# A change to a kernel

A Trainium2 kernel in Tile. Each change is traced through the code before it is run; then its result is given, and at the end why.

## The inputs

The reference program's inputs, by name, type and shape:

~~~text
L0_attn_x: float32 [16, 256, 256]
L0_attn_wq_codes: float32 [256, 2048]
L0_attn_wq_scales: float32 [8, 2048]
L0_attn_bq: float32 [2048]
L0_attn_wk_codes: float32 [256, 2048]
L0_attn_wk_scales: float32 [8, 2048]
L0_attn_bk: float32 [2048]
L0_attn_wv_codes: float32 [256, 2048]
L0_attn_wv_scales: float32 [8, 2048]
L0_attn_bv: float32 [2048]
L0_attn_wo_codes: float32 [2048, 256]
L0_attn_wo_scales: float32 [64, 256]
L0_attn_bo: float32 [256]
L0_ffn_gate_weight: float32 [64, 256]
L0_ffn_Wg: float32 [64, 176, 256]
L0_ffn_Wu: float32 [64, 176, 256]
L0_ffn_Wd: float32 [64, 256, 176]
L0_ffn_Sg: float32 [352, 256]
L0_ffn_Su: float32 [352, 256]
L0_ffn_Sd: float32 [256, 352]
~~~

## The kernel

This version passes the check below. Lines that stand in the diff are not repeated here, as marked.

~~~python
import math
from contextlib import ExitStack
import concourse.bass as bass
import concourse.tile as tile
from concourse import mybir
from concourse._compat import with_exitstack
from concourse.masks import make_identity, make_upper_triangular
F32 = mybir.dt.float32
F32R = mybir.dt.float32r
I32 = mybir.dt.int32
U32 = mybir.dt.uint32
AF = mybir.ActivationFunctionType
ALU = mybir.AluOpType
AX = mybir.AxisListType
PSUM = bass.MemoryType.PSUM
P = 128
B, S, D = 16, 256, 256
NH, HD = 16, 128
FEAT = NH * HD
T = B * S
NC = T // P
DC = D // P
QB = 32
HPG = 4
NPC = NH // HPG
E, M, CAP, K = 64, 176, 96, 6
NG, TG, GS = 8, 3, 8
MH = M // 2
MS = 352
EPS = 1e-5
SC = 1.0 / math.sqrt(HD)
FLOOR = -87.3
# ... lines 33 to 38 stand in the diff
def block_kernel(ctx, tc, x, wq, sq, wk, sk, wv, sv, wo, so, bqk, bv, bo, gateT, wg, wu, wd, sgT, suT, sdT, out):
    nc = tc.nc
    x_v = x.rearrange("(c p) d -> p c d", p=P)
    out_v = out.rearrange("(c p) d -> p c d", p=P)
# ... lines 43 to 54 stand in the diff
    nc.vector.memset(eps_t, EPS)
    make_identity(nc, ident)
    def layer_stats(pool, src, n, tag):
        st = pool.tile([P, n, 6], F32, tag=f"{tag}st", name=f"{tag}st")
        mv = pool.tile([P, n, 2], F32, tag=f"{tag}mv", name=f"{tag}mv")
        for c in range(n):
            nc.vector.bn_stats(st[:, c, :], src[:, c, :])
            nc.vector.bn_aggr(mv[:, c, :], st[:, c, :])
        sd = pool.tile([P, n], F32, tag=f"{tag}sd", name=f"{tag}sd")
        rs = pool.tile([P, n], F32, tag=f"{tag}rs", name=f"{tag}rs")
        nc.scalar.activation(sd, mv[:, :, 1], AF.Sqrt, bias=eps_t)
        nc.vector.reciprocal(rs, sd)
        return mv, rs
    def attention(split):
        wt = F32R if split else F32
        nm_ = "a" if split else "b"
        ph1 = ExitStack()
        wp = ph1.enter_context(tc.tile_pool(name="wp" + nm_, bufs=1))
        cp = ph1.enter_context(tc.tile_pool(name="cp" + nm_, bufs=1))
        at = ph1.enter_context(tc.tile_pool(name="at" + nm_, bufs=2))
        ps = ph1.enter_context(tc.tile_pool(name="ps" + nm_, bufs=2, space=PSUM))
        tri = cp.tile([P, P], F32, name="tri")
        make_upper_triangular(nc, tri, diag=False)
        ones = cp.tile([P, P], F32, name="ones")
        nc.vector.memset(ones, 1.0)
        iota = cp.tile([P, E], F32, name="iota")
# ... lines 81 to 86 stand in the diff
        run = cp.tile([P, E], F32, name="run")
        nc.vector.memset(run, 0.0)
        stage = ExitStack()
# ... lines 90 to 99 stand in the diff
        nc.sync.dma_start(bqk_t, bqk)
        bv_t = cp.tile([P, NH], F32, name="bv_t")
        nc.sync.dma_start(bv_t, bv)
        FW = HPG * HD
        wqs, wks, wvs, wos = [], [], [], []
        if split:
            bits = cp.tile([P, FW], I32, name="bits")
            nc.vector.memset(bits, 0)
        def load_piece(w, codes, scale_rows, f, nm):
            c = wk2.tile([P, f], F32, tag="codes", name=f"c{nm}") if split else w
            nc.sync.dma_start(c, codes)
            s = wk2.tile([P, f], F32, tag="scale", name=f"s{nm}")
            for q in range(P // QB):
                nc.sync.dma_start(s[q * QB : (q + 1) * QB], scale_rows[q].partition_broadcast(QB))
            nc.vector.tensor_mul(w, c, s)
            if split:
                nc.vector.tensor_tensor(bits[:, 0:f], bits[:, 0:f], c.bitcast(I32), ALU.bitwise_or)
        def load_w(codes, scales, lst, nm, j):
            w = wp.tile([P, DC, FW], wt, tag=f"{nm}{j}", name=f"{nm}{j}")
            cols = slice(j * FW, (j + 1) * FW)
            for c in range(DC):
                load_piece(
                    w[:, c, :], codes[c * P : (c + 1) * P, cols],
                    [scales[c * (P // QB) + q, cols] for q in range(P // QB)], FW, f"{nm}{j}_{c}",
                )
            lst.append(w)
        def load_wo(j):
            w = wp.tile([P, HPG, D], wt, tag=f"wo{j}", name=f"wo{j}")
            for k in range(HPG):
                h = j * HPG + k
                load_piece(
                    w[:, k, :], wo[h * P : (h + 1) * P, :],
                    [so[h * (P // QB) + q, :] for q in range(P // QB)], D, f"wo{h}",
                )
            wos.append(w)
        for j in range(NPC):
            load_w(wq, sq, wqs, "wq", j)
            load_w(wk, sk, wks, "wk", j)
            load_w(wv, sv, wvs, "wv", j)
        for c in range(4, NC, 4):
# ... lines 140 to 145 stand in the diff
        nc.sync.dma_start(bo_t, bo.partition_broadcast(P))
        gate_t = cp.tile([P, DC, E], F32, name="gate_t")
        nc.sync.dma_start(gate_t, gateT.rearrange("(c p) e -> p c e", p=P))
        if split:
            sc_bits = cp.tile([P, 4, P], I32, name="sc_bits")
            for i, sv_ in enumerate((sq, sk, sv, so)):
                nc.sync.dma_start(sc_bits[:, i, :].bitcast(F32), sv_.rearrange("a b -> (a b)").rearrange("(p f) -> p f", p=P))
        def parts_of(pool, shape, tag, name, bufs):
            if not split:
                return [pool.tile(shape, F32, tag=tag, name=name, bufs=bufs)]
            return [pool.tile(shape, F32R, tag=f"{tag}{i}", name=f"{name}_{i}", bufs=bufs) for i in range(2)]
        stats = {}
        def in_stats(c0, n):
            mv, rs = layer_stats(cp, xs[:, c0 : c0 + n, :], n, f"in{c0}")
            for c in range(n):
                stats[c0 + c] = (mv[:, c, 0:1], rs[:, c : c + 1])
        xnT = {}
        def norm_in(b):
            xn = at.tile([P, 2, D], F32, tag="xn", name=f"xn{b}")
            for c in range(2):
                mean, rstd = stats[2 * b + c]
                nc.vector.tensor_scalar(xn[:, c, :], xs[:, 2 * b + c, :], mean, rstd, ALU.subtract, ALU.mult)
            pt = ps.tile([P, DC, S], F32, tag="misc", name=f"xnp{b}")
            for dc in range(DC):
                for c in range(2):
                    nc.tensor.transpose(pt[:, dc, c * P : (c + 1) * P], xn[:, c, dc * P : (dc + 1) * P], ident)
            xnT[b] = parts_of(at, [P, DC, S], "xnT", f"xnT{b}", 2)
            nc.scalar.copy(xnT[b][0], pt)
            if split:
                nc.vector.tensor_tensor(xnT[b][1], pt, xnT[b][0].bitcast(F32), ALU.subtract)
        vs = {}
        def project_v(b, j, c):
            if c == 0:
                vs[b, j] = at.tile([P, 2, FW], F32, tag="v", name=f"v{b}_{j}", bufs=2)
            pv = ps.tile([P, FW], F32, tag="misc", name=f"pv{b}_{j}_{c}")
            terms = [(x, dc) for dc in range(DC) for x in xnT[b]]
            for i, (x, dc) in enumerate(terms):
                nc.tensor.matmul(
                    pv, lhsT=x[:, dc, c * P : (c + 1) * P], rhs=wvs[j][:, dc, :],
                    start=i == 0, stop=i == len(terms) - 1,
                )
            nc.scalar.copy(vs[b, j][:, c, :], pv)
        qks, pexp, pT, oT = {}, {}, {}, {}
        def project_qk(b, h):
            j, o = h // HPG, (h % HPG) * HD
            pq = ps.tile([P, 2, S], F32, tag="qk", name=f"pq{b}_{h}")
            for m, w in enumerate((wqs[j], wks[j])):
                terms = [(x, dc) for dc in range(DC) for x in xnT[b]]
                for i, (x, dc) in enumerate(terms):
                    nc.tensor.matmul(
                        pq[:, m, :], lhsT=w[:, dc, o : o + HD], rhs=x[:, dc, :],
                        start=i == 0, stop=i == len(terms) - 1,
                    )
            qk = at.tile([P, 2, S], F32, tag="qk", name=f"qk{b}_{h}", bufs=3)
            nc.vector.tensor_tensor(qk, pq, bqk_t[:, h, :].unsqueeze(2).to_broadcast([P, 2, S]), ALU.add)
            qks[b, h] = qk
        def scores(b, h):
            qk = qks.pop((b, h))
            sc = ps.tile([P, 2, S], F32, tag="sc", name=f"sc{b}_{h}")
            for c in range(2):
                nc.tensor.matmul(sc[:, c, :], lhsT=qk[:, 0, c * P : (c + 1) * P], rhs=qk[:, 1, :], start=True, stop=True)
            nm = at.tile([P, 2], F32, tag="nm", name=f"nm{b}_{h}")
            nc.vector.tensor_reduce(nm, sc, AX.X, ALU.max, negate=True)
            nms = at.tile([P, 2], F32, tag="nms", name=f"nms{b}_{h}")
            nc.vector.tensor_scalar_mul(nms, nm, SC)
            pe = at.tile([P, 2, S], F32, tag="pe", name=f"pe{b}_{h}", bufs=3)
            ssum = at.tile([P, 2], F32, tag="ssum", name=f"ssum{b}_{h}")
            for c in range(2):
                nc.scalar.activation(
                    pe[:, c, :], sc[:, c, :], AF.Exp, bias=nms[:, c : c + 1], scale=SC, accum_out=ssum[:, c : c + 1]
                )
            rs = at.tile([P, 2], F32, tag="rsum", name=f"rsum{b}_{h}")
            nc.vector.reciprocal(rs, ssum)
            for c in range(2):
                nc.vector.tensor_scalar_mul(pe[:, c, :], pe[:, c, :], rs[:, c : c + 1])
            pexp[b, h] = pe
        def turn(b, h):
            pe = pexp.pop((b, h))
            pt = ps.tile([P, 2, S], F32, tag="pt", name=f"pt{b}_{h}", bufs=1)
            for kc in range(2):
                for c in range(2):
                    nc.tensor.transpose(pt[:, kc, c * P : (c + 1) * P], pe[:, c, kc * P : (kc + 1) * P], ident)
            pT[b, h] = at.tile([P, 2, S], F32, tag="pT", name=f"pT{b}_{h}")
            nc.scalar.copy(pT[b, h], pt)
        def weigh(b, h):
            if h == 0:
                oT[b] = parts_of(at, [P, NH, S], "oT", f"oT{b}", 1)
            t = pT.pop((b, h))
            v, o = vs[b, h // HPG], (h % HPG) * HD
            po = ps.tile([P, S], F32, tag="o", name=f"po{b}_{h}", bufs=1)
            for kc in range(2):
                nc.tensor.matmul(po, lhsT=v[:, kc, o : o + HD], rhs=t[:, kc, :], start=kc == 0, stop=kc == 1)
            nc.vector.tensor_scalar_add(oT[b][0][:, h, :], po, bv_t[:, h : h + 1])
            if split:
                nc.vector.scalar_tensor_tensor(
                    oT[b][1][:, h, :], po, bv_t[:, h : h + 1], oT[b][0][:, h, :].bitcast(F32), ALU.add, ALU.subtract
                )
        att = {}
        def project_out(b):
            g = b // 2
            if b % 2 == 0:
                att[g] = at.tile([P, CG, D], F32, tag="att", name=f"att{g}", bufs=1)
            o = oT.pop(b)
            for c in range(2):
                pp = ps.tile([P, D], F32, tag="misc", name=f"pp{b}_{c}")
                terms = [(x, h) for h in range(NH) for x in o]
                for i, (x, h) in enumerate(terms):
                    nc.tensor.matmul(
                        pp, lhsT=x[:, h, c * P : (c + 1) * P], rhs=wos[h // HPG][:, h % HPG, :],
                        start=i == 0, stop=i == len(terms) - 1,
                    )
                nc.vector.tensor_tensor(att[g][:, (b % 2) * 2 + c, :], pp, bo_t, ALU.add)
        def route(g):
            c0 = g * CG
            a = att.pop(g)
            mv, rs = layer_stats(at, a, CG, "n2")
            for c in range(CG):
                nc.vector.tensor_scalar(a[:, c, :], a[:, c, :], mv[:, c, 0:1], rs[:, c : c + 1], ALU.subtract, ALU.mult)
# ... lines 264 to 274 stand in the diff
                pt = ps.tile([P, CG * P], F32, tag="misc", name=f"hp{g}_{dc}")
                for c in range(CG):
                    nc.tensor.transpose(pt[:, c * P : (c + 1) * P], h[:, c, dc * P : (dc + 1) * P], ident)
                nc.scalar.copy(hT[:, dc, :], pt)
            nc.sync.dma_start(hT_d[:, g], hT)
            yield
            pl = ps.tile([P, CG, E], F32, tag="misc", name=f"pl{g}")
            for c in range(CG):
                for dc in range(DC):
                    nc.tensor.matmul(
                        pl[:, c, :], lhsT=hT[:, dc, c * P : (c + 1) * P], rhs=gate_t[:, dc, :],
                        start=dc == 0, stop=dc == DC - 1,
                    )
            mx = rt.tile([P, CG], F32, tag="mx", name=f"mx{g}")
            nc.vector.tensor_reduce(mx, pl, AX.X, ALU.max)
            z = rt.tile([P, CG, E], F32, tag="z", name=f"z{g}")
            nc.vector.tensor_tensor(z, pl, mx.unsqueeze(2).to_broadcast([P, CG, E]), ALU.subtract)
            ez = rt.tile([P, CG, E], F32, tag="ez", name=f"ez{g}")
            nc.scalar.activation(ez, z, AF.Exp)
            zs = rt.tile([P, CG], F32, tag="zs", name=f"zs{g}")
            nc.vector.tensor_reduce(zs, ez, AX.X, ALU.add)
            zr = rt.tile([P, CG], F32, tag="zr", name=f"zr{g}")
            nc.vector.reciprocal(zr, zs)
            yield
            gm = rt.tile([P, CG, NG], F32, tag="gm", name=f"gm{g}")
            nc.vector.tensor_reduce(gm, z.rearrange("p c (g s) -> p c g s", s=GS), AX.X, ALU.max)
            gv = rt.tile([P, CG, 8], F32, tag="gv", name=f"gv{g}")
            gi = rt.tile([P, CG, 8], U32, tag="gi", name=f"gi{g}")
            for c in range(CG):
                nc.vector.max(gv[:, c, :], gm[:, c, :])
                nc.vector.max_index(gi[:, c, :], gv[:, c, :], gm[:, c, :])
            gf = rt.tile([P, CG, TG], F32, tag="gf", name=f"gf{g}")
            nc.vector.tensor_copy(gf, gi[:, :, 0:TG])
            go = rt.tile([P, CG, TG, NG], F32, tag="go", name=f"go{g}")
            nc.vector.tensor_tensor(
                go, iota[:, 0:NG].unsqueeze(1).unsqueeze(1).to_broadcast([P, CG, TG, NG]),
                gf.unsqueeze(3).to_broadcast([P, CG, TG, NG]), ALU.is_equal,
            )
            gk = rt.tile([P, CG, NG], F32, tag="gk", name=f"gk{g}")
            nc.vector.tensor_reduce(gk, go.rearrange("p c k g -> p c g k"), AX.X, ALU.add)
            gb = rt.tile([P, CG, NG], F32, tag="gb", name=f"gb{g}")
            nc.vector.tensor_scalar(gb, gk, -FLOOR, FLOOR, ALU.mult, ALU.add)
            key = rt.tile([P, CG, E], F32, tag="key", name=f"key{g}")
            key4 = key.rearrange("p c (g s) -> p (c g) s", s=GS)
            nc.vector.scalar_tensor_tensor(
                key4, z.rearrange("p c (g s) -> p (c g) s", s=GS), FLOOR,
                gk.rearrange("p c g -> p (c g)").unsqueeze(2).to_broadcast([P, CG * NG, GS]), ALU.max, ALU.mult,
            )
            nc.vector.tensor_tensor(
                key4, key4, gb.rearrange("p c g -> p (c g)").unsqueeze(2).to_broadcast([P, CG * NG, GS]), ALU.add
            )
            yield
            kv = rt.tile([P, CG, 8], F32, tag="kv", name=f"kv{g}")
            ki = rt.tile([P, CG, 8], U32, tag="ki", name=f"ki{g}")
            for c in range(CG):
                nc.vector.max(kv[:, c, :], key[:, c, :])
# ... lines 331 to 339 stand in the diff
                kf.unsqueeze(2).to_broadcast([P, CG * K, E]), ALU.is_equal,
            )
            yield
            mk = rt.tile([P, CG, E], F32, tag="mk", name=f"mk{g}")
            nc.vector.tensor_reduce(mk, oh.rearrange("p (c k) e -> p c e k", k=K), AX.X, ALU.add)
            pp = ps.tile([P, CG, E], F32, tag="misc", name=f"pos{g}")
            for c in range(CG):
                nc.tensor.matmul(pp[:, c, :], lhsT=ones, rhs=run, start=True, stop=False)
# ... lines 348 to 356 stand in the diff
            pk = rt.tile([P, CG * K], F32, tag="pk", name=f"pk{g}")
            nc.vector.tensor_reduce(pk, oh, AX.X, ALU.add)
            pc = rt.tile([P, CG * K], F32, tag="pc", name=f"pc{g}")
# ... lines 360 to 366 stand in the diff
            si = rt.tile([P, CG * K], I32, tag="si", name=f"si{g}", bufs=2)
            nc.vector.tensor_copy(si, ov)
            for c in range(CG):
                for k in range(K):
                    ins = nc.gpsimd.indirect_dma_start(
                        out=buf_d[:, :],
                        out_offset=bass.IndirectOffsetOnAxis(ap=si[:, c * K + k : c * K + k + 1], axis=0),
                        in_=h[:, c, :], in_offset=None,
                        bounds_check=E * CAP - 1, oob_is_err=False,
# ... lines 376 to 381 stand in the diff
            project_v(0, 0, c)
        steps = [(b, h) for b in range(B) for h in range(NH)]
        n = len(steps)
        routing = []
        for i in range(n + 4):
            if i < n:
                b, h = steps[i]
                if i == 8:
                    in_stats(4, NC - 4)
                if h == 10 and b + 1 < B:
                    norm_in(b + 1)
                project_qk(b, h)
            if 1 <= i <= n:
                scores(*steps[i - 1])
            if i < n and i % 2 == 0 and i + HPG < n:
                bb, hh = steps[i + HPG]
                project_v(bb, hh // HPG, (i % HPG) // 2)
            if 2 <= i <= n + 1:
                turn(*steps[i - 2])
            if i >= 4 and i % NH == 3:
                bb = i // NH - 1
                project_out(bb)
                if bb % 2 == 1:
                    routing.append(route(bb // 2))
            if 3 <= i <= n + 2:
                weigh(*steps[i - 3])
            if routing and next(routing[0], 0) == 0:
                routing.pop(0)
        for r in routing:
            for _ in r:
                pass
        flag = None
        if split:
            nc.vector.tensor_scalar(bits, bits, LOW, None, ALU.bitwise_and)
            nc.vector.tensor_scalar(sc_bits, sc_bits, MANT, None, ALU.bitwise_and)
            f2 = cp.tile([P, 2], F32, name="f2")
            nc.vector.tensor_reduce(f2[:, 0:1], bits, AX.X, ALU.max)
            nc.vector.tensor_reduce(f2[:, 1:2], sc_bits.rearrange("p a b -> p (a b)"), AX.X, ALU.max)
            f1 = cp.tile([P, 1], F32, name="f1")
            nc.vector.tensor_reduce(f1, f2, AX.X, ALU.max)
            pf = ps.tile([1, P], F32, tag="misc", name="pf")
            nc.tensor.transpose(pf, f1, ident)
            ff = cp.tile([1, 1], F32, name="ff")
            nc.vector.tensor_reduce(ff, pf, AX.X, ALU.max)
            flag = keep.tile([1, 1], I32, name="flag")
# ... lines 427 to 566 stand in the diff
    from concourse.bass_utils import run_bass_kernel_spmd
    a = {k: np.asarray(v) for k, v in inputs.items()}
    A, F = "L0_attn_", "L0_ffn_"
    def experts_in(w):
        return w.reshape(E, M, DC, P).transpose(3, 0, 2, 1)
    arrays = {
        "x": a[A + "x"].reshape(T, D),
        "wq": a[A + "wq_codes"], "sq": a[A + "wq_scales"],
        "wk": a[A + "wk_codes"], "sk": a[A + "wk_scales"],
        "wv": a[A + "wv_codes"], "sv": a[A + "wv_scales"],
        "wo": a[A + "wo_codes"], "so": a[A + "wo_scales"],
        "bqk": np.stack([a[A + "bq"].reshape(NH, HD).T, a[A + "bk"].reshape(NH, HD).T], axis=2),
        "bv": a[A + "bv"].reshape(NH, HD).T,
        "bo": a[A + "bo"],
        "gateT": a[F + "gate_weight"].T,
        "wg": experts_in(a[F + "Wg"]),
        "wu": experts_in(a[F + "Wu"]),
        "wd": a[F + "Wd"].reshape(E, D, 2, MH).transpose(3, 0, 2, 1),
        "sgT": a[F + "Sg"].T, "suT": a[F + "Su"].T, "sdT": a[F + "Sd"].T,
    }
    arrays = {k: np.ascontiguousarray(v) for k, v in arrays.items()}
    nc = bacc.Bacc("TRN2", target_bir_lowering=False, num_devices=1)
    args = [
        nc.dram_tensor(k, v.shape, mybir.dt.from_np(v.dtype), kind="ExternalInput").ap() for k, v in arrays.items()
    ]
    args.append(nc.dram_tensor("out", (T, D), F32, kind="ExternalOutput").ap())
    with tile.TileContext(nc) as tc:
        block_kernel(tc, *args)
    r = run_bass_kernel_spmd(nc, [arrays], core_ids=[0])
    return r.results[0]["out"].reshape(B, S, D)
~~~

## The check

Each version is built for the chip and then run in the instruction-level simulator with its race detector on. The run must end, and the outputs must be finite and agree with the reference within bounds. A version can fail by a data race, a semaphore race, a deadlock, NaN or inf, wrong values, a read of memory that it has not written, or a refusal by the build. The simulator fills memory that was never written with NaN and refuses most reads of bytes that still belong to an earlier tile. Tile gives a tile its slot at its first write; tiles of one tag take their slots in the order in which the code first writes them, while other ready work may be reordered; a deadlock over slots is found when the kernel is built.

## Change 1, to the kernel above

~~~diff
--- before.py
+++ after.py
@@ -33,6 +33,9 @@
 EG = 4
 CG = 4
 MS_CH = [(0, 128), (128, 128), (256, 96)]
+RW = D + 16
+ME, MW = D + 1, D + 1 + K
+SG0 = NC // CG // 2
 LOW = 0xFFF
 MANT = 0x7FFFFF
 @with_exitstack
@@ -43,12 +46,11 @@
     dram = ctx.enter_context(tc.tile_pool(name="dram", bufs=1, space=bass.MemoryType.DRAM))
     h_d = dram.tile([T, D], F32, name="h_d")
     hT_d = dram.tile([P, NC // CG, DC, CG * P], F32, name="hT_d")
-    buf_d = dram.tile([E * CAP, D], F32, name="buf_d")
-    eo_d = dram.tile([E * CAP, D], F32, name="eo_d")
+    ovT_d = dram.tile([E, T], F32, name="ovT_d")
+    buf_d = dram.tile([E * CAP, RW], F32, name="buf_d")
+    y_ds = [dram.tile([T + CAP, D], F32, name=f"y{i}_d") for i in range(2)]
     keep = ctx.enter_context(tc.tile_pool(name="keep", bufs=1))
     xs = keep.tile([P, NC, D], F32, name="xs")
-    slots = keep.tile([P, NC, K], I32, name="slots")
-    topw = keep.tile([P, NC, 8], F32, name="topw")
     lastt = keep.tile([P, E], F32, name="lastt")
     ident = keep.tile([P, P], F32, name="ident")
     eps_t = keep.tile([P, 1], F32, name="eps_t")
@@ -81,6 +83,8 @@
         nc.gpsimd.iota(iota, [[1, E]], base=0, channel_multiplier=0, allow_small_or_imprecise_dtypes=True)
         tokid = cp.tile([P, NC], F32, name="tokid")
         nc.gpsimd.iota(tokid, [[P, NC]], base=0, channel_multiplier=1, allow_small_or_imprecise_dtypes=True)
+        toki = cp.tile([P, NC], I32, name="toki")
+        nc.gpsimd.iota(toki, [[P, NC]], base=0, channel_multiplier=1)
         far = cp.tile([P, 1], F32, name="far")
         nc.gpsimd.iota(far, [[0, 1]], base=8192, channel_multiplier=8192, allow_small_or_imprecise_dtypes=True)
         nc.vector.memset(lastt, 0.0)
@@ -90,10 +94,10 @@
         wk2 = stage.enter_context(tc.tile_pool(name="wk2" + nm_, bufs=2))
         zero = wk2.tile([P, 1024], F32, name="zero", bufs=1)
         nc.gpsimd.memset(zero, 0.0)
-        nc.gpsimd.dma_start(
-            buf_d.rearrange("(p r s) d -> p r (s d)", p=P, s=4),
-            zero.unsqueeze(1).to_broadcast([P, E * CAP // (P * 4), 1024]),
-        )
+        empty = wk2.tile([CAP, RW], F32, name="empty", bufs=1)
+        nc.gpsimd.memset(empty, 0.0)
+        nc.gpsimd.iota(empty[:, D : D + 1].bitcast(I32), [[0, 1]], base=T, channel_multiplier=1)
+        nc.gpsimd.memset(empty[:, ME : ME + K], -1.0)
         for c in range(0, 4, 2):
             nc.sync.dma_start(xs[:, c : c + 2, :], x_v[:, c : c + 2, :])
         bqk_t = cp.tile([P, NH, 2], F32, name="bqk_t")
@@ -140,6 +144,14 @@
             nc.sync.dma_start(xs[:, c : c + 4, :], x_v[:, c : c + 4, :])
         for j in range(NPC):
             load_wo(j)
+        nc.sync.dma_start(buf_d.rearrange("(e c) d -> c e d", c=CAP), empty.unsqueeze(1).to_broadcast([CAP, E, RW]))
+        for i, y_d in enumerate(y_ds):
+            r0 = (0 if i else SG0) * CG * P
+            n = (T - r0) // (P * 4)
+            nc.sync.dma_start(
+                y_d[r0:T].rearrange("(p r s) d -> p r (s d)", p=P, s=4), zero.unsqueeze(1).to_broadcast([P, n, 1024])
+            )
+            nc.sync.dma_start(y_d[T : T + CAP], zero[0:CAP, 0:D])
         stage.close()
         rt = ph1.enter_context(tc.tile_pool(name="rt" + nm_, bufs=1, reuse_waits="tile"))
         bo_t = cp.tile([P, D], F32, name="bo_t")
@@ -264,11 +276,12 @@
             x1 = xs[:, c0 : c0 + CG, :]
             nc.vector.tensor_add(x1, x1, a)
             yield
-            h = rt.tile([P, CG, D], F32, tag="h", name=f"h{g}", bufs=2)
+            h = rt.tile([P, CG, RW], F32, tag="h", name=f"h{g}", bufs=2)
             mv, rs = layer_stats(at, x1, CG, "n3")
             for c in range(CG):
-                nc.vector.tensor_scalar(h[:, c, :], x1[:, c, :], mv[:, c, 0:1], rs[:, c : c + 1], ALU.subtract, ALU.mult)
-            nc.sync.dma_start(h_d.rearrange("(c p) d -> p c d", p=P)[:, c0 : c0 + CG, :], h)
+                nc.vector.tensor_scalar(h[:, c, 0:D], x1[:, c, :], mv[:, c, 0:1], rs[:, c : c + 1], ALU.subtract, ALU.mult)
+            nc.sync.dma_start(h_d.rearrange("(c p) d -> p c d", p=P)[:, c0 : c0 + CG, :], h[:, :, 0:D])
+            nc.vector.tensor_copy(h[:, :, D].bitcast(I32), toki[:, c0 : c0 + CG])
             yield
             hT = rt.tile([P, DC, CG * P], F32, tag="hT", name=f"hT{g}")
             for dc in range(DC):
@@ -331,9 +344,12 @@
                 nc.vector.max_index(ki[:, c, :], kv[:, c, :], key[:, c, :])
             ek = rt.tile([P, CG, 8], F32, tag="ek", name=f"ek{g}")
             nc.scalar.activation(ek, kv, AF.Exp)
-            nc.vector.tensor_tensor(topw[:, c0 : c0 + CG, :], ek, zr.unsqueeze(2).to_broadcast([P, CG, 8]), ALU.mult)
+            nc.vector.tensor_tensor(
+                h[:, :, MW : MW + K], ek[:, :, 0:K], zr.unsqueeze(2).to_broadcast([P, CG, K]), ALU.mult
+            )
             kf = rt.tile([P, CG * K], F32, tag="kf", name=f"kf{g}")
             nc.vector.tensor_copy(kf.rearrange("p (c k) -> p c k", k=K), ki[:, :, 0:K])
+            nc.vector.tensor_copy(h[:, :, ME : ME + K], ki[:, :, 0:K])
             oh = rt.tile([P, CG * K, E], F32, tag="oh", name=f"oh{g}")
             nc.vector.tensor_tensor(
                 oh, iota.unsqueeze(1).to_broadcast([P, CG * K, E]),
@@ -348,9 +364,9 @@
                 nc.tensor.matmul(pp[:, c, :], lhsT=tri, rhs=mk[:, c, :], start=False, stop=True)
                 nc.vector.tensor_add(run, run, mk[:, c, :])
             for c in range(CG):
-                lt = rt.tile([P, E], F32, tag="lt", name=f"lt{g}_{c}", bufs=2)
-                nc.vector.tensor_scalar_mul(lt, mk[:, c, :], tokid[:, c0 + c : c0 + c + 1])
-                nc.vector.tensor_tensor(lastt, lastt, lt, ALU.max)
+                nc.vector.scalar_tensor_tensor(
+                    lastt, mk[:, c, :], tokid[:, c0 + c : c0 + c + 1], lastt, ALU.mult, ALU.max
+                )
             yield
             oh4 = oh.rearrange("p (c k) e -> p c k e", k=K)
             nc.vector.tensor_tensor(oh4, oh4, pp.unsqueeze(2).to_broadcast([P, CG, K, E]), ALU.mult)
@@ -360,7 +376,6 @@
             nc.vector.tensor_scalar_min(pc, pk, float(CAP - 1))
             sf = rt.tile([P, CG * K], F32, tag="sf", name=f"sf{g}")
             nc.vector.scalar_tensor_tensor(sf, kf, float(CAP), pc, ALU.mult, ALU.add)
-            nc.vector.tensor_copy(slots[:, c0 : c0 + CG, :], sf.rearrange("p (c k) -> p c k", k=K))
             ov = rt.tile([P, CG * K], F32, tag="ov", name=f"ov{g}")
             nc.vector.tensor_scalar(ov, pk, float(CAP - 1), far, ALU.is_ge, ALU.mult)
             nc.vector.tensor_add(ov, ov, sf)
@@ -376,6 +391,17 @@
                     )
                     tc.declare_no_dep(ins.ins, group="scatter" + nm_, reason="no two write one row within the bound")
                     tc.add_to_no_dep_group("scatter" + nm_, ins.ins)
+            yield
+            wov = rt.tile([P, CG, E], F32, tag="wov", name=f"wov{g}")
+            nc.vector.scalar_tensor_tensor(wov, pp, float(CAP - 1), mk, ALU.is_ge, ALU.mult)
+            nc.vector.tensor_tensor(ez, ez, zr.unsqueeze(2).to_broadcast([P, CG, E]), ALU.mult)
+            nc.vector.tensor_tensor(wov, wov, ez, ALU.mult)
+            pt = ps.tile([E, CG * P], F32, tag="misc", name=f"wovp{g}")
+            for c in range(CG):
+                nc.tensor.transpose(pt[:, c * P : (c + 1) * P], wov[:, c, :], ident)
+            ovT = rt.tile([E, CG * P], F32, tag="ovT", name=f"ovT{g}")
+            nc.scalar.copy(ovT, pt)
+            nc.sync.dma_start(ovT_d[:, c0 * P : (c0 + CG) * P], ovT)
         in_stats(0, 4)
         norm_in(0)
         for c in range(2):
@@ -427,140 +453,203 @@
             nc.vector.tensor_scalar_min(flag, ff, 1.0)
         ph1.close()
         return flag
-    flag = attention(True)
-    more = nc.values_load(flag[0:1, 0:1], min_val=0, max_val=1)
-    with tc.If(more != 0):
-        attention(False)
-    with ExitStack() as ph1:
-        ps = ph1.enter_context(tc.tile_pool(name="psl", bufs=1, space=PSUM))
-        rt = ph1.enter_context(tc.tile_pool(name="rtl", bufs=1))
-        pl = ps.tile([E, P], F32, tag="misc", name="lastp")
+    def ffn(nm_):
+        ph2 = ExitStack()
+        ewp = ph2.enter_context(tc.tile_pool(name="ewp" + nm_, bufs=4, reuse_waits="tile"))
+        cp = ph2.enter_context(tc.tile_pool(name="cp2" + nm_, bufs=1, reuse_waits="tile"))
+        ep = ph2.enter_context(tc.tile_pool(name="ep" + nm_, bufs=2, reuse_waits="tile"))
+        ps = ph2.enter_context(tc.tile_pool(name="ps2" + nm_, bufs=2, space=PSUM, reuse_waits="tile"))
+        iota = cp.tile([CAP, E], F32, name="eiota")
+        nc.gpsimd.iota(iota, [[1, E]], base=0, channel_multiplier=0, allow_small_or_imprecise_dtypes=True)
+        last = cp.tile([CAP, 1], F32, name="last")
+        nc.gpsimd.iota(last, [[0, 1]], base=0, channel_multiplier=1, allow_small_or_imprecise_dtypes=True)
+        nc.vector.tensor_scalar(last, last, float(CAP - 1), None, ALU.is_equal)
+        ol = cp.tile([E, D], F32, name="ol")
+        pl = ps.tile([E, P], F32, tag="o", name="lastp")
         nc.tensor.transpose(pl, lastt, ident)
-        lf = rt.tile([E, 1], F32, tag="lf", name="lf")
+        lf = cp.tile([E, 1], F32, name="lf")
         nc.vector.tensor_reduce(lf, pl, AX.X, ALU.max)
-        li = rt.tile([E, 1], I32, tag="li", name="li")
+        li = cp.tile([E, 1], I32, name="li")
         nc.vector.tensor_copy(li, lf)
-        hl = rt.tile([E, D], F32, tag="hl", name="hl")
+        hl = cp.tile([E, D], F32, name="hl")
         nc.gpsimd.indirect_dma_start(
             out=hl, out_offset=None, in_=h_d[:, :],
             in_offset=bass.IndirectOffsetOnAxis(ap=li[:, 0:1], axis=0),
             bounds_check=T - 1, oob_is_err=False,
         )
-        nc.sync.dma_start(buf_d.rearrange("(e c) d -> e c d", c=CAP)[:, CAP - 1, :], hl)
-    ewp = ctx.enter_context(tc.tile_pool(name="ewp", bufs=3, reuse_waits="tile"))
-    cp = ctx.enter_context(tc.tile_pool(name="cp2", bufs=1, reuse_waits="tile"))
-    ep = ctx.enter_context(tc.tile_pool(name="ep", bufs=2))
-    ps = ctx.enter_context(tc.tile_pool(name="ps2", bufs=3, space=PSUM))
-    NR = EG * CAP // P
-    bufTs, wts, acts, obs = {}, {}, {}, {}
-    def load_group(g):
-        w_g = ewp.tile([P, EG, DC, M], F32, tag="wg", name=f"wg{g}")
-        nc.sync.dma_start(w_g, wg[:, g * EG : (g + 1) * EG])
-        w_u = ewp.tile([P, EG, DC, M], F32, tag="wu", name=f"wu{g}")
-        nc.sync.dma_start(w_u, wu[:, g * EG : (g + 1) * EG])
-        w_d = ewp.tile([MH, EG, 2, D], F32, tag="wd", name=f"wd{g}")
-        nc.sync.dma_start(w_d, wd[:, g * EG : (g + 1) * EG])
-        wts[g] = (w_g, w_u, w_d)
-    def turn_group(g):
-        bn = ep.tile([P, NR, D], F32, tag="bn", name=f"bn{g}", bufs=3)
-        nc.sync.dma_start(
-            bn, buf_d.rearrange("(g r p) d -> g p r d", p=P, r=NR)[g]
-        )
-        bufTs[g] = ep.tile([P, DC, EG * CAP], F32, tag="bT", name=f"bT{g}")
-        for dc in range(DC):
-            pt = ps.tile([P, EG * CAP], F32, tag="a", name=f"bp{g}_{dc}", bufs=5)
-            for r in range(NR):
-                nc.tensor.transpose(pt[:, r * P : (r + 1) * P], bn[:, r, dc * P : (dc + 1) * P], ident)
-            nc.vector.tensor_copy(bufTs[g][:, dc, :], pt)
-    def expert_in(e):
-        g, j = e // EG, e % EG
-        pg = ps.tile([MH, 4, CAP], F32, tag="a", name=f"pg{e}", bufs=5)
-        for m in range(2):
-            for mc in range(2):
+        nc.sync.dma_start(buf_d.rearrange("(e c) d -> e c d", c=CAP)[:, CAP - 1, 0:D], hl)
+        sg_t = cp.tile([P, DC, MS], F32, name="sg_t")
+        nc.sync.dma_start(sg_t, sgT.rearrange("(c p) m -> p c m", p=P))
+        su_t = cp.tile([P, DC, MS], F32, name="su_t")
+        nc.sync.dma_start(su_t, suT.rearrange("(c p) m -> p c m", p=P))
+        sd_t = cp.tile([P, len(MS_CH), D], F32, name="sd_t")
+        for i, (m0, m) in enumerate(MS_CH):
+            nc.sync.dma_start(sd_t[0:m, i, :], sdT[m0 : m0 + m, :])
+        hTs = {}
+        def load_h(g):
+            hTs[g] = ep.tile([P, DC, CG * P], F32, tag="hT", name=f"hs{g}")
+            nc.sync.dma_start(hTs[g], hT_d[:, g])
+        aTs = {}
+        def shared_in(g):
+            hT = hTs.pop(g)
+            aTs[g] = ep.tile([P, len(MS_CH), CG * P], F32, tag="aT", name=f"aT{g}")
+            for i, (m0, m) in enumerate(MS_CH):
+                pgu = []
+                for w in (sg_t, su_t):
+                    pg = ps.tile([P, CG * P], F32, tag="a", name=f"sp{g}_{i}", bufs=4)
+                    for dc in range(DC):
+                        nc.tensor.matmul(
+                            pg[0:m, :], lhsT=w[:, dc, m0 : m0 + m], rhs=hT[:, dc, :], start=dc == 0, stop=dc == DC - 1
+                        )
+                    pgu.append(pg)
+                sg = ep.tile([P, CG * P], F32, tag="ssg", name=f"ssg{g}_{i}")
+                nc.scalar.activation(sg[0:m, :], pgu[0][0:m, :], AF.Silu)
+                nc.vector.tensor_mul(aTs[g][0:m, i, :], sg[0:m, :], pgu[1][0:m, :])
+        def shared_out(po, g, c, start, stop):
+            for i, (m0, m) in enumerate(MS_CH):
+                nc.tensor.matmul(
+                    po, lhsT=aTs[g][0:m, i, c * P : (c + 1) * P], rhs=sd_t[0:m, i, :],
+                    start=start and i == 0, stop=stop and i == len(MS_CH) - 1,
+                )
+        NG_ = E // EG
+        wts, bns, bufTs, wcs, prods, acts, obs = {}, {}, {}, {}, {}, {}, {}
+        def load_group(g):
+            w_g = ewp.tile([P, EG, DC, M], F32, tag="wg", name=f"wg{g}")
+            nc.sync.dma_start(w_g, wg[:, g * EG : (g + 1) * EG])
+            w_u = ewp.tile([P, EG, DC, M], F32, tag="wu", name=f"wu{g}")
+            nc.sync.dma_start(w_u, wu[:, g * EG : (g + 1) * EG])
+            w_d = ewp.tile([MH, EG, 2, D], F32, tag="wd", name=f"wd{g}")
+            nc.sync.dma_start(w_d, wd[:, g * EG : (g + 1) * EG])
+            wts[g] = (w_g, w_u, w_d)
+        def load_buf(g):
+            bns[g] = ep.tile([CAP, EG, RW], F32, tag="bn", name=f"bn{g}", bufs=3)
+            nc.sync.dma_start(bns[g], buf_d.rearrange("(g j c) d -> g c j d", j=EG, c=CAP)[g])
+        def turn_group(g):
+            bn = bns[g]
+            bufTs[g] = ep.tile([P, DC, EG * CAP], F32, tag="bT", name=f"bT{g}")
+            for dc in range(DC):
+                pt = ps.tile([P, EG * CAP], F32, tag="a", name=f"bp{g}_{dc}", bufs=4)
+                for j in range(EG):
+                    nc.tensor.transpose(
+                        pt[:, j * CAP : (j + 1) * CAP], bn[:, j, dc * P : (dc + 1) * P], ident[0:CAP, 0:CAP]
+                    )
+                nc.vector.tensor_copy(bufTs[g][:, dc, :], pt)
+            eq = ep.tile([CAP, EG, K], F32, tag="eq", name=f"eq{g}")
+            nc.vector.tensor_tensor(
+                eq, bn[:, :, ME : ME + K],
+                iota[:, g * EG : (g + 1) * EG].unsqueeze(2).to_broadcast([CAP, EG, K]), ALU.is_equal,
+            )
+            nc.vector.tensor_tensor(eq, eq, bn[:, :, MW : MW + K], ALU.mult)
+            wcs[g] = ep.tile([CAP, EG], F32, tag="wc", name=f"wc{g}")
+            nc.vector.tensor_reduce(wcs[g], eq, AX.X, ALU.add)
+            nc.vector.tensor_scalar_add(wcs[g], wcs[g], last[:, 0:1])
+        def expert_in(e):
+            g, j = e // EG, e % EG
+            pg = ps.tile([CAP, 2, M], F32, tag="a", name=f"pg{e}", bufs=4)
+            for m in range(2):
                 for dc in range(DC):
                     nc.tensor.matmul(
-                        pg[:, m * 2 + mc, :], lhsT=wts[g][m][:, j, dc, mc * MH : (mc + 1) * MH],
-                        rhs=bufTs[g][:, dc, j * CAP : (j + 1) * CAP], start=dc == 0, stop=dc == DC - 1,
+                        pg[:, m, :], lhsT=bufTs[g][:, dc, j * CAP : (j + 1) * CAP],
+                        rhs=wts[g][m][:, j, dc, :], start=dc == 0, stop=dc == DC - 1,
                     )
-        sg = ep.tile([MH, 2, CAP], F32, tag="sg", name=f"sg{e}")
-        nc.scalar.activation(sg, pg[:, 0:2, :], AF.Silu)
-        acts[e] = ep.tile([MH, 2, CAP], F32, tag="act", name=f"act{e}")
-        nc.vector.tensor_mul(acts[e], sg, pg[:, 2:4, :])
-    def expert_out(e):
-        g, j = e // EG, e % EG
-        if j == 0:
-            obs[g] = ep.tile([CAP, EG, D], F32, tag="ob", name=f"ob{g}")
-        a = acts.pop(e)
-        po = ps.tile([CAP, D], F32, tag="o", name=f"eo{e}")
-        for mc in range(2):
-            nc.tensor.matmul(po, lhsT=a[:, mc, :], rhs=wts[g][2][:, j, mc, :], start=mc == 0, stop=mc == 1)
-        nc.scalar.copy(obs[g][:, j, :], po)
-        if j == EG - 1:
-            nc.sync.dma_start(
-                eo_d.rearrange("(g j c) d -> g c j d", j=EG, c=CAP)[g], obs.pop(g)
-            )
-    load_group(0)
-    load_group(1)
-    sg_t = cp.tile([P, DC, MS], F32, name="sg_t")
-    nc.sync.dma_start(sg_t, sgT.rearrange("(c p) m -> p c m", p=P))
-    su_t = cp.tile([P, DC, MS], F32, name="su_t")
-    nc.sync.dma_start(su_t, suT.rearrange("(c p) m -> p c m", p=P))
-    sd_t = cp.tile([P, len(MS_CH), D], F32, name="sd_t")
-    for i, (m0, m) in enumerate(MS_CH):
-        nc.sync.dma_start(sd_t[0:m, i, :], sdT[m0 : m0 + m, :])
-    turn_group(0)
-    for e in range(E + 1):
-        g, j = e // EG, e % EG
-        if e < E:
-            if j == 0 and g + 2 < E // EG:
+            sg = ep.tile([CAP, M], F32, tag="sg", name=f"sg{e}")
+            nc.scalar.activation(sg, pg[:, 0, :], AF.Silu)
+            prods[e] = ep.tile([CAP, M], F32, tag="prod", name=f"prod{e}")
+            nc.vector.tensor_mul(prods[e], sg, pg[:, 1, :])
+        def expert_turn(e):
+            a = prods.pop(e)
+            pt = ps.tile([MH, 2, CAP], F32, tag="t", name=f"ap{e}")
+            for mc in range(2):
+                nc.tensor.transpose(pt[:, mc, :], a[:, mc * MH : (mc + 1) * MH], ident[0:CAP, 0:CAP])
+            acts[e] = ep.tile([MH, 2, CAP], F32, tag="act", name=f"act{e}")
+            nc.vector.tensor_copy(acts[e], pt)
+        def expert_out(e):
+            g, j = e // EG, e % EG
+            if j == 0:
+                obs[g] = ep.tile([CAP, EG, D], F32, tag="ob", name=f"ob{g}")
+            a = acts.pop(e)
+            po = ps.tile([CAP, D], F32, tag="o", name=f"eo{e}")
+            for mc in range(2):
+                nc.tensor.matmul(po, lhsT=a[:, mc, :], rhs=wts[g][2][:, j, mc, :], start=mc == 0, stop=mc == 1)
+            nc.scalar.mul(obs[g][:, j, :], po, wcs[g][:, j : j + 1])
+            y_d = y_ds[e % 2]
+            nc.gpsimd.indirect_dma_start(
+                out=y_d[:, :], out_offset=bass.IndirectOffsetOnAxis(ap=bns[g][:, j, D : D + 1].bitcast(I32), axis=0),
+                in_=obs[g][:, j, :], in_offset=None,
+                bounds_check=T + CAP - 1, oob_is_err=True, compute_op=ALU.add,
+            )
+            if j == EG - 1:
+                nc.sync.dma_start(ol[g * EG : (g + 1) * EG, :], obs[g][CAP - 1 : CAP, :, :])
+        load_h(0)
+        load_group(0)
+        load_h(1)
+        load_group(1)
+        for g in range(SG0):
+            if g + 2 < SG0:
+                load_h(g + 2)
                 load_group(g + 2)
-            if j == 1 and g + 1 < E // EG:
-                turn_group(g + 1)
-            expert_in(e)
-        if e >= 1:
-            expert_out(e - 1)
-    for g in range(NC // CG):
-        c0 = g * CG
-        hT = ep.tile([P, DC, CG * P], F32, tag="hT", name=f"hs{g}")
-        nc.sync.dma_start(hT, hT_d[:, g])
-        aT = ep.tile([P, len(MS_CH), CG * P], F32, tag="aT", name=f"aT{g}")
-        for i, (m0, m) in enumerate(MS_CH):
-            pgu = []
-            for w in (sg_t, su_t):
-                pg = ps.tile([P, CG * P], F32, tag="a", name=f"sp{g}_{i}", bufs=5)
-                for dc in range(DC):
+            shared_in(g)
+            s = ep.tile([P, CG, D], F32, tag="y", name=f"s{g}")
+            for c in range(0, CG, 2):
+                po = ps.tile([P, 2, D], F32, tag="o", name=f"so{g}_{c}")
+                for i in range(2):
+                    shared_out(po[:, i, :], g, c + i, True, True)
+                nc.scalar.copy(s[:, c : c + 2, :], po)
+            nc.sync.dma_start(y_ds[0][g * CG * P : (g + 1) * CG * P].rearrange("(c p) d -> p c d", p=P), s)
+        load_buf(0)
+        load_buf(1)
+        turn_group(0)
+        for e in range(E + 2):
+            g, j = e // EG, e % EG
+            if e < E:
+                if j == 0 and 4 <= g + 3 < NG_:
+                    load_group(g + 3)
+                if j == 0 and g + 2 < NG_:
+                    load_buf(g + 2)
+                if j == 1 and g + 1 < NG_:
+                    turn_group(g + 1)
+                expert_in(e)
+            if 1 <= e <= E:
+                expert_turn(e - 1)
+            if e >= 2:
+                expert_out(e - 2)
+        order = [x for i in range(SG0) for x in (SG0 + i, i)]
+        load_h(order[0])
+        load_h(order[2])
+        for n, g in enumerate(order):
+            c0 = g * CG
+            if g >= SG0:
+                shared_in(g)
+                if n + 4 < len(order):
+                    load_h(order[n + 4])
+            y01 = [ep.tile([P, CG, D], F32, tag=f"y{i}", name=f"y{i}_{g}") for i in range(2)]
+            for i in range(2):
+                nc.sync.dma_start(y01[i], y_ds[i][c0 * P : (c0 + CG) * P].rearrange("(c p) d -> p c d", p=P))
+            ovT = ep.tile([E, CG * P], F32, tag="ovT", name=f"ovT{g}")
+            nc.sync.dma_start(ovT, ovT_d[:, c0 * P : (c0 + CG) * P])
+            y = ep.tile([P, CG, D], F32, tag="y", name=f"y{g}")
+            nc.gpsimd.tensor_add(y, y01[0], y01[1])
+            for c in range(0, CG, 2):
+                po = ps.tile([P, 2, D], F32, tag="o", name=f"ov{g}_{c}")
+                for i in range(2):
+                    if g >= SG0:
+                        shared_out(po[:, i, :], g, c + i, True, False)
                     nc.tensor.matmul(
-                        pg[0:m, :], lhsT=w[:, dc, m0 : m0 + m], rhs=hT[:, dc, :], start=dc == 0, stop=dc == DC - 1
+                        po[:, i, :], lhsT=ovT[:, (c + i) * P : (c + i + 1) * P], rhs=ol, start=g < SG0, stop=True
                     )
-                pgu.append(pg)
-            sg = ep.tile([P, CG * P], F32, tag="ssg", name=f"ssg{g}_{i}")
-            nc.scalar.activation(sg[0:m, :], pgu[0][0:m, :], AF.Silu)
-            nc.vector.tensor_mul(aT[0:m, i, :], sg[0:m, :], pgu[1][0:m, :])
-        y = ep.tile([P, CG, D], F32, tag="y", name=f"y{g}")
-        for c in range(CG):
-            gk = ep.tile([P, K, D], F32, tag="gk", name=f"gk{g}_{c}", bufs=6)
-            for k in range(K):
-                nc.gpsimd.indirect_dma_start(
-                    out=gk[:, k, :], out_offset=None, in_=eo_d[:, :],
-                    in_offset=bass.IndirectOffsetOnAxis(ap=slots[:, c0 + c, k : k + 1], axis=0),
-                    bounds_check=E * CAP - 1, oob_is_err=False,
-                )
-            po = ps.tile([P, D], F32, tag="o", name=f"so{g}_{c}")
-            for i, (m0, m) in enumerate(MS_CH):
-                nc.tensor.matmul(
-                    po, lhsT=aT[0:m, i, c * P : (c + 1) * P], rhs=sd_t[0:m, i, :],
-                    start=i == 0, stop=i == len(MS_CH) - 1,
-                )
-            for k in range(K):
-                nc.vector.scalar_tensor_tensor(
-                    y[:, c, :], gk[:, k, :], topw[:, c0 + c, k : k + 1], po if k == 0 else y[:, c, :],
-                    ALU.mult, ALU.add,
-                )
-        mv, rs = layer_stats(ep, y, CG, "n4")
-        for c in range(CG):
-            nc.vector.tensor_scalar(y[:, c, :], y[:, c, :], mv[:, c, 0:1], rs[:, c : c + 1], ALU.subtract, ALU.mult)
-        nc.vector.tensor_add(y, y, xs[:, c0 : c0 + CG, :])
-        nc.sync.dma_start(out_v[:, c0 : c0 + CG, :], y)
+                nc.vector.tensor_tensor(y[:, c : c + 2, :], y[:, c : c + 2, :], po, ALU.add)
+            mv, rs = layer_stats(ep, y, CG, "n4")
+            for c in range(CG):
+                nc.vector.tensor_scalar(y[:, c, :], y[:, c, :], mv[:, c, 0:1], rs[:, c : c + 1], ALU.subtract, ALU.mult)
+            nc.gpsimd.tensor_add(y, y, xs[:, c0 : c0 + CG, :])
+            nc.sync.dma_start(out_v[:, c0 : c0 + CG, :], y)
+        ph2.close()
+    flag = attention(True)
+    ffn("a")
+    more = nc.values_load(flag[0:1, 0:1], min_val=0, max_val=1)
+    with tc.If(more != 0):
+        attention(False)
+        ffn("b")
 def kernel(**inputs):
     import numpy as np
     import concourse.bacc as bacc
~~~

### Trace

1. The diff, hunk by hunk.
- Constants: `RW` = 272, `ME` = 257, `MW` = 263, `SG0` = 32 // 4 // 2 = 4.
- DRAM: `buf_d` widens to [6144, 272]; new `ovT_d` [64, 4096] and two `y_ds` [4192, 256]; `eo_d` goes, and from `keep` `slots` and `topw` go.
- New `toki` [128, 32] I32 in `cp`.
- The zero fill of `buf_d` goes; new `empty` [96, 272] in `wk2`.
- Sync DMAs fill `buf_d` from `empty` and `y_ds` from `zero`.
- Tag `h` becomes [128, 4, 272]; column 256 takes the token id.
- Columns 263..268 of `h` take weights, 257..262 expert ids.
- `lastt` is updated by one fused op; tag `lt` goes.
- The `slots` copy goes.
- New route stage: `wov`, PSUM tag `misc` tile [64, 512], `ovT`, store to `ovT_d`.
- The expert part becomes `ffn(nm_)`, called twice; PSUM tags `a` (4), `o` (2), `t` (2); scatter-add into `y_ds`; new `ol` [64, 256].

2. Is every byte of `empty` and of the DRAM fills written? `nc.gpsimd.memset(empty, 0.0)` covers all 272 columns. The iota then puts 4096..4191 in column 256, and columns 257..262 become -1. `y_ds[0]` has r0 = 4·4·128 = 2048 and n = 2048/512 = 4, so rows 2048..4095 are zeroed. `y_ds[1]` has r0 = 0 and n = 8. Rows 0..2047 of `y_ds[0]` come from `s` for g = 0..3, ahead of the first scatter-add. Rows 4096..4191 are zeroed in both. Coverage is complete.

3. Who writes each column of `h` before it is read? The tile is allocated by `rt.tile([P, CG, RW], F32, tag="h", ..., bufs=2)`. Its writers are:
- `h[:, c, 0:D]`: columns 0..255.
- `h[:, :, D]`: column 256.
- `h[:, :, ME : ME + K]`: columns 257..262.
- `h[:, :, MW : MW + K]`: columns 263..268.

Columns 269, 270 and 271 have no writer, and no memset of `h` is printed. The function `route` is covered by the kernel text and the hunks together.

4. Who reads `h`? The store to `h_d` was narrowed to `h[:, :, 0:D]`, and the transposes read `dc * P : (dc + 1) * P`, which stays below 256. The scatter was left as it stood: `out=buf_d[:, :]`, `in_=h[:, c, :]`. With the new shape this source is [128, 272], which matches the 272-wide rows of `buf_d`, so the shapes agree and the DMA is built.

5. The first trip. `route(0)` is appended at i = 35 (bb = 35 // 16 − 1 = 1). It advances one stage per i, and it reaches the scatter a few steps later. For g = 0, c = 0, k = 0 the DMA reads 272·4 = 1088 bytes per partition. Bytes 1076..1087 are columns 269..271.
Pool `rt` opens after `stage.close()`, so the slot of `h0` may lie over the former `codes`, `scale`, `zero` or `empty` bytes, or over memory never used. In the first case the bytes belong to an earlier tile; in the second they were never written. For g = 2 the slot is that of `h0` again, with the same gap, and likewise through g = 7.
Does the bound skip the read? `bounds_check=E * CAP - 1` drops only rows where `pk` ≥ 95. In chunk 0 `run` is 0 and partition 0 has position 0, so its row is in bounds and is moved. The read of unwritten bytes happens on every schedule.

6. Would those three columns reach the output? `load_buf` copies all 272 columns into `bn`, but the transposes use 0..255, `eq` uses 257..268, and the index uses 256. Nothing computes on 269..271, so a NaN there stays out of `out`. The fault is the read itself.

7. The new route stage. `pp` is read by `scalar_tensor_tensor(wov, pp, ..., mk, ...)` after a further `yield`, with one PSUM input, which is legal. Tag `misc` has 2 slots, so `pos{g}` holds one for two more steps while `project_v` and `norm_in` tiles rotate through the other. The `wov` op depends on no later `misc` tile, so the slot is released and no cycle forms. `wovp` is [64, 512] fp32, 2 KiB, one bank. `ez` has its earlier reader `zs` first, and Tile orders the in-place multiply after it.

8. PSUM in `ffn`. Tag `a` holds `sp` at 2048 B, `bp` at 384·4 = 1536 B and `pg` at 2·176·4 = 1408 B: 4 banks. Tag `o` holds at most [128, 2, 256], 2048 B: 2 banks. Tag `t` holds 768 B: 2 banks. The total is 8 of 8, after `ph1.close()`.
In `po[:, i, :]` group i = 0 ends before group i = 1 starts. The Trainium skill, "PSUM — Partial Sum Buffer", states that a first matmul clears bits and leaves data, so the finished half survives. For g ≥ 4 `shared_out(..., True, False)` starts the group, and for g < 4 the `ovT` matmul does.

9. SBUF in `ffn`, per partition. `ewp`: 4·(5632 + 5632 + 8192) = 77824. `cp2`: about 2816·2 + 3072 + 1024·2 + small, 11.3 KB. `ep`: `hT` 8192, `aT` 12288, `ssg` 4096, `bn` 13056, `bT` 6144, `sg` 1408, `prod` 1408, `act` 1536, `ob` 8192, `y` 8192, `y0` and `y1` 16384, `ovT` 4096, small, about 86 KB. `keep`: 32768 + 1 KB. The sum is near 204 KiB in round terms: 77824 + 11300 + 86000 + 33800 = 208924 B, against about 212992 B.

10. That lies within 5 KiB, so in bytes: `ep` large tags give 84992, and `eq` 192, `wc` 64, `n4` tiles about 384 bring 85632. `cp2` is 256 + 5632 + 3072 + 2048 + 96 = 11104. `keep` is 32768 + 256 + 512 + 64 = 33600. The total is 208160, about 4.7 KiB under the limit. It fits, with little margin for padding.

11. Slots. The prelude loads weight groups 0, 1, 2, 3 into 4 slots; group 4 is loaded at e = 4, while group 0 is last read by `expert_out(3)` at e = 5. Its DMA waits, and `load_buf(3)` also waits for `bn0`, whose last reader is the scatter of expert 3. That scatter needs only `bn0`, `wts[0]` and `wcs[0]`, all loaded earlier, so the wait ends. `load_h(2)` is written before `shared_in(0)` with 2 slots and ends the same way.

12. Scatter-add. The Trainium skill, "DMA: Bandwidth & Descriptors", warns that indices must be unique within one DMA. A token occurs once per expert, and empty rows carry 4096 + c. Row 95 keeps index 4191, since `hl` overwrites only `0:D`; its weight is 0 + `last` = 1. No `declare_no_dep` is printed here, so adds into one `y_d` are ordered by Tile.

13. `dma_start(ol[4g : 4g+4, :], obs[g][95:96, :, :])` pairs [4, 256] with [1, 4, 256]: 1024 elements each, partitions in dim 0 on both sides. How the builder treats the differing ranks is not printed, and the verdict does not rest on it.

14. Weighing. A build refusal over the tight space or the `ol` shapes is possible but not shown. The read in steps 3 to 5 is certain on every schedule and comes in the first `attention` call, before any `ffn` work. The forecast is a failure at the first scatter, where `in_=h[:, c, :]` reads columns 269..271, unwritten or still owned by an earlier tile.

Verdict before the run: it reads memory that it has not written, or goes out of bounds (chance of passing: 17 in 100).

### Result

The version read memory that it had not written, or went out of bounds.

~~~text
RuntimeError: Attempt to read data for sbuf tensor h0_2296 (id: 412) accessed memory that's potentially conflicting with
  - zero_108 (line 95, id: 17)
~~~

## Trying a fix

Steps 3 to 5 found this fault: `h0_2296` is read by the scatter in columns 269..271, never written, over the bytes of `zero_108`. A repair can write those columns before `in_=h[:, c, :]`; a memset keeps whole-row scatters and also covers the later trips.

~~~diff
--- before.py
+++ after.py
@@ -283,4 +283,5 @@
             nc.sync.dma_start(h_d.rearrange("(c p) d -> p c d", p=P)[:, c0 : c0 + CG, :], h[:, :, 0:D])
             nc.vector.tensor_copy(h[:, :, D].bitcast(I32), toki[:, c0 : c0 + CG])
+            nc.vector.memset(h[:, :, MW + K : RW], 0.0)
             yield
             hT = rt.tile([P, DC, CG * P], F32, tag="hT", name=f"hT{g}")
~~~

Columns 0..255, 256, 257..262, 263..268 and now 269..271 cover all 272, so every scatter source is written. The memset adds no tile and no space, and Tile orders it before the scatters. The remaining risk lies behind the first fault: the scatter-adds into `y_ds`, the `ol` copy and the second `ffn` have not yet been run. No fault is visible there on paper, so a pass is more likely than not. Chance of passing: 81 in 100.

The patched version passed the check.

The pass confirms that the memset cures the fault; by the code, columns 269..271 are now defined before each scatter, in `attention(True)` and `attention(False)` alike. It adds one small write per trip and gives up no part of the change. The patched version was not run on a chip. The result does not show that the `tc.If` branch, and so the second `ffn`, was executed. No other place needs the same repair. A write is not the only way: rows without the padding (`RW = D + 13`, columns 0..268) would leave no unwritten column to read, but that form was not run.

## Why change 1 failed

The deciding rule is the check's: most reads of bytes that still belong to an earlier tile are refused, and this scatter's is one of them. The column gap comes from the code. Before the change `h` was `[P, CG, D]`, and the `tensor_scalar` loop wrote every column that the scatter read. By the code only the checker objects: the stale bytes would travel to `buf_d` and `bn`, where nothing computes on those columns (chip not run).

The trace in hindsight. Steps 3 to 5 decided it, and the message settles step 5's alternative in favour of bytes of an earlier tile.

Step 11 is false in "needs only `bn0`, `wts[0]` and `wcs[0]`": that scatter reads `obs[0][:, 3, :]`, built also from `bufTs[0]`, and follows the fill of `y_ds[1]` and expert 1's add. The conclusion of no deadlock held.

The total of 208160 B in step 10 recounts correctly from its parts. The build succeeded, which settles the space, the slots and the `ol` DMA that step 13 left to the builder. No second fault showed. The patched version keeps that DMA and the scatter-adds and passes, which settles nothing about the chip.

To carry over. When a tile is widened to carry extra columns with padding, list the writer of every column and compare that with each unchanged full-width read such as `h[:, c, :]`, which grows with the shape. Under this check, which refuses most reads of such bytes, padding that is never computed on should still be written before an instruction or DMA reads it, or the read should leave it out.
